# A change to a kernel

A Trainium2 kernel in raw Bass. Each change is traced through the code before it is run; then its result is given, and at the end why.

## The inputs

The reference program's inputs, by name, type and shape:

~~~text
L0_attn_x: float32 [2, 2048, 256]
L0_attn_Wq: float32 [256, 256]
L0_attn_bq: float32 [256]
L0_attn_Wk: float32 [256, 256]
L0_attn_bk: float32 [256]
L0_attn_Wv: float32 [256, 256]
L0_attn_bv: float32 [256]
L0_attn_Wo: float32 [256, 256]
L0_attn_bo: float32 [256]
L0_ffn_gamma_x: float32 [256]
L0_ffn_gamma_slot: float32 [256]
L0_ffn_slot_embeds: float32 [8, 128, 256]
L0_ffn_w1: float32 [256, 1024]
L0_ffn_w2: float32 [1024, 256]
L0_c: float32 [2, 256]
L0_wmod: float32 [256, 1536]
L1_attn_ln_gamma: float32 [256]
L1_attn_ln_beta: float32 [256]
L1_attn_W_in: float32 [256, 1160]
L1_attn_b_in: float32 [1160]
L1_attn_A_log: float32 [8]
L1_attn_D_skip: float32 [8]
L1_attn_dt_bias: float32 [8]
L1_attn_W_out: float32 [512, 256]
L1_attn_b_out: float32 [256]
L1_ffn_gate_w: float32 [16, 256]
L1_ffn_Wg: float32 [16, 512, 256]
L1_ffn_Wu: float32 [16, 512, 256]
L1_ffn_Wd: float32 [16, 256, 512]
L1_ffn_Ws_g: float32 [512, 256]
L1_ffn_Ws_u: float32 [512, 256]
L1_ffn_Ws_d: float32 [256, 512]
L1_c: float32 [2, 256]
L1_wmod: float32 [256, 1536]
~~~

## The kernel

This version passes the check below. Parts that the changes do not touch are left out, as marked.

~~~python
import concourse.bass as bass
from concourse import mybir
from contextlib import ExitStack
F32 = mybir.dt.float32
BF16 = mybir.dt.bfloat16
I32 = mybir.dt.int32
ALU = mybir.AluOpType
FR = mybir.dt.float32r
ACT = mybir.ActivationFunctionType
AX = mybir.AxisListType.X
P = 128
B, T, C = 2, 2048, 256
CH = C // P
NTB = T // P
NT = B * NTB
GT = 4
GW = GT * P
NG = NTB // GT
NMOD = 6
SA, CA, GA, SB, CB, GB = range(NMOD)
# ... lines 21 to 23 left out
E, SL = 8, 128
# ... lines 25 to 42 left out
def exact_matmul(nc, out, ah, al, bh, bl, start, stop):
    nc.tensor.matmul(out, ah, bh, start=start, stop=False)
    nc.tensor.matmul(out, al, bh, start=False, stop=False)
    return nc.tensor.matmul(out, ah, bl, start=False, stop=stop)
# ... lines 47 to 56 left out
def finish_stats(nc, chain, powed, m, n0, n1, eps=LN_EPS):
# ... lines 58 to 60 left out
    def vector():
        dve.tensor_tensor(mean, st[:, :, 1], st[:, :, 4], ALU.add).then_inc(chain, 1)
        dve.tensor_tensor(tmp, st[:, :, 1], st[:, :, 4], ALU.subtract).then_inc(chain, 1)
# ... lines 64 to 74 left out
def attention(nc, m, w):
    scale = float(C) ** -0.5
    with ExitStack() as ctx:
        sb, ps, sem = setup(nc, ctx)
        SLOTS = NG + 1
# ... lines 80 to 95 left out
        RING = 3
# ... lines 97 to 102 left out
        keys0 = nc.alloc_sbuf_tensor_at("o_keys0", [P, CH, SLOTS * GW], F32, offset=kh_at)
        keys1 = nc.alloc_sbuf_tensor_at("o_keys1", [P, CH, SLOTS * GW], F32, offset=kl_at)
        vals0 = nc.alloc_sbuf_tensor_at("o_vals0", [P, SLOTS * GT, C], F32, offset=vh_at)
        vals1 = nc.alloc_sbuf_tensor_at("o_vals1", [P, SLOTS * GT, C], F32, offset=vl_at)
# ... lines 107 to 112 left out
        rows = [vals0[0:B, GT + k, :] for k in range(GT)] + [vals1[0:B, GT + k, :] for k in range(2)]
        cs0 = vals1[:, GT + 2:2 * GT, :].rearrange("p k (b n) -> p k b n", b=B)
        by_two = lambda v: v.rearrange("p (k c) -> p k c", k=CH)
        raw_wvo, wvo = by_two(keys1[:, 0, second_slot]), by_two(keys1[:, 1, second_slot])
        bo, vbb = keys0[:, 0, GW:GW + C], by_two(keys0[:, 0, GW + C:2 * GW])
        kbb, sgn = by_two(keys0[:, 1, GW:GW + C]), keys0[:, 1, GW + C:2 * GW]
        m.area_at, m.seh_at = kh_at, hs_at
        m.seh = nc.alloc_sbuf_tensor_at("o_seh", [P, CH, NS], FR, offset=hs_at)
# ... lines 121 to 126 stand in the diff
        pS = ps("b_pS", [P, T])
        pT = ps("b_pT", [P, RING, GW])
        pO = ps("b_pO", [P, C])
        names = ("centred normed weighed summed along rowed s_ready top_done lifted nmax_done exp_done t_ready hi_done lo_done "
                 "pv_done rden_done x_done part_done ones_set shaped c_in slots_in fold_in qk_in silu spread_out fold_ps raw_done small_ps "
                 "small_done gated v_high v_low sgn stats stat_chain powed vrow_sum gated_rows stored opened squared clamped "
# ... lines 133 to 137 left out
        wm_in = [[sem(f"b_wm_in{l}{c}") for c in range(NMOD // 2)] for l in range(2)]
# ... lines 139 to 144 left out
        bank = [n % 2 * (T // 2) if short[n] else 0 for n in range(NT)]
# ... lines 146 to 180 left out
        at = {j: i for i, j in enumerate(jobs)}
# ... lines 182 to 203 left out
        def mod_in(i, src, which):
            part = src[:, which * C:(which + 1) * C]
# ... lines 206 to 212 left out
        def _(sp):
# ... lines 214 to 228 left out
            for k in range(NMOD):
                sp.dma_start(m.mod_dram[1][:, k, :], rows[k]).then_inc(s["stored"], 16)
            sp.wait_ge(s["stored"], 16 * NMOD)
# ... lines 232 to 237 stand in the diff
            nc.gpsimd.memset(m.ident[:], 0.0).then_inc(s["ones_set"], 1)
            nc.gpsimd.memset(m.mask[:], 0.0).then_inc(s["ones_set"], 1)
# ... lines 240 to 251 left out
            def value_row(b):
                pool.wait_ge(s["raw_done"], 3)
# ... lines 254 to 282 left out
            for i, n in enumerate(row_steps):
                some = slice(row_tiles[n][0], row_tiles[n][-1] + 1)
                pool.wait_ge(s["row_clamped"], i + 1)
                nc.gpsimd.tensor_tensor(ssx[:, some], ssx[:, some], m.neghalf[:, some], ALU.pow).then_inc(s["row_powed"], 1)
        @block.tensor
        def _(pe):
# ... lines 289 to 292 left out
            def modulation(job):
# ... lines 294 to 302 left out
                last.then_inc(s["t_ready"], 1)
            def key_in_query(job):
# ... lines 305 to 309 left out
                last.then_inc(s["t_ready"], 1)
# ... lines 311 to 327 left out
            def turn(job):
# ... lines 329 to 335 left out
                last.then_inc(s["t_ready"], 1)
            def turn_embeddings(job):
# ... lines 338 to 342 left out
                last.then_inc(s["t_ready"], 1)
            def query(job):
# ... lines 345 to 350 left out
                last.then_inc(s["t_ready"], 1)
            def value(job):
# ... lines 353 to 360 left out
                last.then_inc(s["t_ready"], 1)
            def scores(n):
# ... lines 363 to 366 left out
                if n == 0:
                    pe.wait_ge(s["raw_done"], 3)
                    pe.wait_ge(s["small_done"], 1)
                    pe.wait_ge(s["shaped"], 2)
                if n >= 2 or n and not alone:
                    pe.wait_ge(s["exp_done"], n - 1 if alone else n)
# ... lines 373 to 392 left out
            def weighted(job):
# ... lines 394 to 398 left out
                for j in range(width(n, g) // P):
                    keys = slice(j * P, (j + 1) * P)
# ... lines 401 to 419 left out
        def _(act):
            def high(job):
                kind, p, o = job
# ... lines 423 to 515 left out
        def _(dve):
# ... lines 517 to 548 left out
            def low(job):
                kind, p, o = job
# ... lines 551 to 600 left out
                nc.vector.tensor_scalar(nmax[:, two], lifted[:, two], along[:, t:t + 1], -scale, ALU.subtract, ALU.mult).then_inc(s["nmax_done"], 1)
# ... lines 602 to 613 left out
            def stats(p):
# ... lines 615 to 621 left out
                nc.vector.tensor_tensor(tmp, st[:, :, 1], st[:, :, 4], ALU.subtract).then_inc(s["stat_chain"], 1)
# ... lines 623 to 629 left out
            def weights_low(b):
                dve.wait_ge(s["v_high"], b + 1)
                nc.vector.tensor_tensor(m.wvol[:, b], wvo, m.wvoh[:, b].bitcast(F32), ALU.subtract).then_inc(s["v_low"], 1)
            def output_weights():
                dve.wait_ge(s["raw_done"], 1)
# ... lines 635 to 648 left out
            def centre(t):
                dve.wait_ge(half_powed, 1)
                nc.vector.scalar_tensor_tensor(out=m.xn[t], in0=m.x[:, t, :], scalar=m.mean[:, t:t + 1], in1=m.mod[:, 0, CB, :],
                                               op0=ALU.subtract, op1=ALU.mult).then_inc(s["row_centred"], 1)
# ... lines 653 to 656 left out
            def clamp(tiles):
                dve.wait_ge(s["row_squared"], tiles[-1] + 1)
                some = ssx[:, tiles[0]:tiles[-1] + 1]
                nc.vector.tensor_scalar(some, some, 1e-24, None, ALU.max).then_inc(s["row_clamped"], 1)
# ... lines 661 to 719 left out
HID = 4 * C
HT = HID // P
# ... lines 722 to 731 left out
def soft_mixture(nc, m, w):
    with ExitStack() as ctx:
        sb, ps, sem = setup(nc, ctx)
        KB = 1024
        placed = lambda name, shape, offset, dt=F32: nc.alloc_sbuf_tensor_at("d_" + name, shape, dt, offset=offset)
        gx, sl, junk = m.mod[:, 1, GA, :], m.mod[:, 0, GA, :], m.mod[:, 0, GA, :]
        eT = [m.mod[:, b, SA:CA + 1, :].rearrange("p k c -> p (k c)") for b in range(2)]
        ES = E // SH
        PW = C + 1
        raw = [sb("d_raw0", [P, T])]
# ... lines 742 to 745 left out
        part = sb("d_part", [P, 2, NG])
        neg = sb("d_neg", [P, HEADS])
        assert nc.sbuf_base <= m.area_at
        area = m.area_at
        xn, seh, sel, top = m.xn, m.seh, m.sel, placed("top", [P, T], m.seT_at)
        xTh, xTl_at = placed("xTh", [P, CH, T], area + 44 * KB, FR), area + 64 * KB
        xTl = placed("xTl", [P, CH, T], xTl_at, FR)
        w1, w2 = placed("w1", [P, CH, HID], xTl_at), placed("w2", [P, HT, C], xTl_at + CH * HID * 4)
        w1l = placed("w1l", [P, CH, HID], xTl_at, FR)
        slots_lows = [placed(f"slots_low{a}", [P, CH, 512], at, FR) for a, at in enumerate((sp0_at, area + 136 * KB))]
        w1h = placed("w1h", [P, CH, HID], area + 44 * KB, FR)
        slots_high = [placed(f"slots_high{a}", [P, CH, 512], area + (52 + 4 * a) * KB, FR) for a in range(SH)]
# ... lines 758 to 766 stand in the diff
        m.winh, m.winl = placed("winh", [P, CH, DT0], kept, FR), placed("winl", [P, CH, DT0], kept + W_BYTES, FR)
        m.cs = placed("cs", [P, NT, 4, HEADS], kept + 2 * W_BYTES)
        m.upto, cumT, m.after, m.ones = [placed(n, [P, P], kept + 22 * KB + k * KB // 2) for k, n in enumerate(("upto", "cumT", "after", "ones"))]
        m.bias, m.u0 = placed("bias", [P, DT0], kept + 24 * KB), placed("u0", [P, B, CH, P], kept + 29 * KB)
        m.etot = placed("etot", [STATE, NT, HEADS], kept + 31 * KB)
        m.wogl, m.wogh = placed("wogl", [P, B, INNER // P, C], kept + 32 * KB, FR), placed("wogh", [P, B, INNER // P, C], kept + 40 * KB, FR)
        assert 2 * W_BYTES + 4 * KB == 22 * KB and DT0 * 4 <= 5 * KB
        first_h, first_l = [placed(n, [P, CH, P], area + k * KB, FR) for k, n in enumerate(("first_h", "first_l"))]
# ... lines 775 to 782 left out
        pT = ps("d_pT", [P, 2, GW])
        pO = ps("d_pO", [P, 2, 512])
# ... lines 785 to 799 left out
        ust = free[:, 40:40 + 24].rearrange("p (a t s) -> p a t s", a=2, t=2)
        umv = free[:, 64:64 + 8].rearrange("p (a t s) -> p a t s", a=2, t=2)
        urs, unb = free[:, 72:76].rearrange("p (a t) -> p a t", a=2), free[:, 76:80].rearrange("p (a t) -> p a t", a=2)
# ... lines 803 to 809 stand in the diff
                 "win_in winh winl wout_in gates_in wog wogh ones_set shaped bias_in bb_in u0_in "
                 "vectors_in f_exp f_u f_chain f_log f_dA f_cum f_sums f_kept f_turned f_cumT f_out").split()
        s = {n: sem("d_" + n) for n in names}
        u_out = [sem(f"d_u_out{k}") for k in range(2)]
        block = ctx.enter_context(nc.Block())
        last_vector, last_gpsimd = finish_stats(nc, s["stat_chain"], s["stat_powed"], m, NTB, NT)
        HALF = T // 2
# ... lines 817 to 824 left out
        def bank(b, et, g):
            return (b * E + et) * NG + g + 1
        turn_at = {q: q + 1 for q in range(PAIRS - 1)}
        dt_at = {q: q + 2 for q in range(PAIRS - 2)}
        seq = []
# ... lines 830 to 841 left out
        at = {k: n for n, k in enumerate(seq)}
# ... lines 843 to 845 left out
        def decay_cols(k):
            a, z, _ = DECAYS[k]
            return slice(0, (z - a) * HEADS)
        def by_head(k, v):
            return v[:, decay_cols(k)].rearrange("p (t h) -> p t h", h=HEADS)
        def decay_tiles(k):
            return slice(*DECAYS[k][:2])
# ... lines 853 to 865 stand in the diff
                sp.dma_start(w2[:], w["w2"].rearrange("(h p) n -> p h n", p=P)).then_inc(s["w_in"], 16)
            def state_mods(b):
                sp.dma_start(umod[b][:], m.mod_dram[1][b, SA:GA + 1, :].partition_broadcast(P)).then_inc(s["mods_in"], 16)
                sp.dma_start(ubout[b][:], w["b_out"].partition_broadcast(P)).then_inc(s["mods_in"], 16)
            def turned_out(b, q):
                await_copy(sp, at[b, "u", q, 0])
                cols = slice((b * NTB + 2 * q) * P, (b * NTB + 2 * q + 2) * P)
# ... lines 873 to 876 left out
                sp.wait_ge(s["tops_in"], 32 * b + 16)
                sp.dma_start(top[:], m.tops_dram.rearrange("t n -> (t n)").partition_broadcast(P)).then_inc(s["tops_in"], 16)
# ... lines 879 to 884 stand in the diff
            sp.dma_start(uwdt, w["W_in"][:, DT0:PROJ].rearrange("(h p) n -> p h n", p=P)).then_inc(s["small_in"], 16)
            sp.dma_start(ugb, w["ln_cols"]).then_inc(s["small_in"], 16)
# ... lines 887 to 896 left out
            sp.wait_ge(s["t_ready"], at[1, "slots", E - 1, 0] + 1)
# ... lines 898 to 908 left out
            sp.dma_start(m.x[:, NTB:NT, :], m.x_dram).then_inc(s["x_back"], 16)
# ... lines 910 to 926 left out
            for q in range(PAIRS):
# ... lines 928 to 932 left out
                if q == 1:
                    sp.wait_ge(u_out[0], 16 * (PAIRS // 2 + 1))
                    for b in range(B):
                        sp.dma_start(m.u0[:, b], m.uT_dram[:, :, b * T:b * T + P]).then_inc(s["u0_in"], 16)
# ... lines 937 to 946 left out
        def _(pool):
# ... lines 948 to 969 left out
            for b in range(B):
# ... lines 971 to 976 left out
                pool.wait_ge(s["h_ready"], (b + 1) * SH * HT)
                for a in range(SH):
                    nc.gpsimd.memset(sp_[a][:].rearrange("p (e c) -> p e c", c=PW)[:, :, C:PW], 1.0).then_inc(s["ones_done"], 1)
            pool.wait_ge(s["sl_ready"], B * E)
# ... lines 981 to 988 left out
            state_rows(1)
        @block.vector
# ... lines 991 to 1002 stand in the diff
                                                   op0=ALU.subtract, op1=ALU.mult).then_inc(s["centred"], 1)
                for k in range(GT):
# ... lines 1005 to 1008 left out
            def first_weights_low(k):
                dve.wait_ge(s["xT_high"], part_no["w1", k])
                nc.vector.tensor_tensor(w1l[:, k], w1[:, k], w1h[:, k].bitcast(F32), ALU.subtract).then_inc(s["xT_low"], 1)
            def slots_low(a):
                dve.wait_ge(s["xT_high"], part_no["slots", a])
                nc.vector.tensor_tensor(slots_lows[a][:], slotsT[a], slots_high[a][:].bitcast(F32), ALU.subtract).then_inc(s["xT_low"], 1)
            def second_weights_low(k):
                js = slice(k * HT // 2, (k + 1) * HT // 2)
                dve.wait_ge(s["xT_high"], part_no["w2", k])
                nc.vector.tensor_tensor(w2l[:, js], w2[:, js], w2h[:, js].bitcast(F32), ALU.subtract).then_inc(s["xT_low"], 1)
            def hidden_low(a, j):
                dve.wait_ge(s["xT_high"], part_no["hid", a * HT + j])
                nc.vector.tensor_tensor(hid_low[:, j], hid[:, j], hid_high[j][:].bitcast(F32), ALU.subtract).then_inc(s["xT_low"], 1)
# ... lines 1022 to 1024 left out
            def rows(b, g):
                dve.wait_ge(s["powed"], g + 1)
                if g == 0:
                    dve.wait_ge(s["sl_ready"], b * E)
                for k in range(GT):
                    nc.vector.scalar_tensor_tensor(out=xn[g * GT + k], in0=hg[:, g % 2, k, :], scalar=ss[:, g % 2, k:k + 1],
                                                   in1=gx, op0=ALU.mult, op1=ALU.mult).then_inc(s["xn_done"], 1)
            def turned_low(b, g):
                n = b * NG + g + 1
                cols = slice(g * GW, (g + 1) * GW)
                dve.wait_ge(s["xT_high"], n + (SPLIT if b else 0))
# ... lines 1036 to 1046 stand in the diff
                nc.vector.tensor_scalar(nmax[:, et % 2:et % 2 + 1], nmax[:, et % 2:et % 2 + 1], -1.0, None,
                                        ALU.mult).then_inc(s["nmax_done"], 1)
            def tops(b, et):
                dve.wait_ge(s["raw_done"], bank(b, et, NG - 1))
                if et > 1:
                    dve.wait_ge(s["top_done"], b * (E - 1) + et - 1)
                nc.vector.tensor_tensor(top[:], raw[0][:] if et == 1 else top[:], raw[et][:], ALU.max).then_inc(s["top_done"], 1)
            def copy_t(b, key):
                n = at[(b,) + key]
                dve.wait_ge(s["t_ready"], n + 1)
                kind, et, g = key
                if kind == "exp":
                    nc.vector.tensor_copy(eT[g % 2], pT[:, n % 2]).then_inc(s["t_copied_d"], 1)
                else:
                    nc.vector.tensor_copy(slotsT[et // ES][:, :, et % ES * P:(et % ES + 1) * P],
                                          pT[:, n % 2, 0:C].rearrange("p (h n) -> p h n", h=CH)).then_inc(s["t_copied_d"], 1)
            def scale_slots(b, et):
                n = b * E + et + 1
                r = rsum[:, et % 2:et % 2 + 1]
                dve.wait_ge(s["exp_done"], n)
                nc.vector.reciprocal(r, esum[:, et % 2:et % 2 + 1]).then_inc(s["rsum_done"], 1)
                dve.wait_ge(s["rsum_done"], n)
                dve.wait_ge(s["sl_ready"], n)
                if et:
                    dve.wait_ge(s["t_ready"], at[b, "slots", et - 1, 0] + 1)
                nc.vector.tensor_scalar(sl, pO[:, et % 2, 0:C], r, None, ALU.mult).then_inc(s["sl_scaled"], 1)
            def row_tops(b, h):
                dve.wait_ge(s["mt_ready"], b * 3 + h + 1)
                nc.vector.tensor_reduce(rmax[:, h * NH:(h + 1) * NH], pT[:].rearrange("p s (t n) -> p (s t) n", n=P), AX, ALU.max).then_inc(s["rmax_done"], 1)
            def keep_tops(b):
                dve.wait_ge(s["mt_ready"], b * 3 + 3)
                nc.vector.tensor_copy(token_tops, pT[0:NTB, 0, 0:P]).then_inc(s["tops_kept"], 1)
            def shift(b, e):
                if e == 0:
                    dve.wait_ge(s["tops_in"], 32 * (b + 1))
                nc.vector.tensor_tensor(raw[e][:], raw[e][:], top[:], ALU.subtract).then_inc(s["shifted"], 1)
            def processed(b, e):
                dve.wait_ge(s["y_ready"], b * E + e + 1)
                nc.vector.tensor_tensor(proc[e][:, 0:C], pO[:, e % 2, 0:C], m.mod[:, b, GB, :], ALU.mult).then_inc(s["y_done"], 1)
            def update(b, t):
# ... lines 1087 to 1089 left out
                nc.vector.reciprocal(r, pO[:, t % 2, C:PW]).then_inc(s["crs_done"], 1)
                dve.wait_ge(s["crs_done"], n)
                nc.vector.scalar_tensor_tensor(out=xt, in0=pO[:, t % 2, 0:C], scalar=r, in1=xt,
                                               op0=ALU.mult, op1=ALU.add).then_inc(s["x_done"], 1)
                dve.wait_ge(s["x_done"], n)
                nc.vector.bn_stats(m.st[:, b * NTB + t, :], xt).then_inc(s["st_done"], 1)
            def row_stats(b, q):
# ... lines 1097 to 1101 left out
                nc.vector.tensor_tensor(tmp, st[:, :, 1], st[:, :, 4], ALU.subtract).then_inc(s["u_chain"], 1)
# ... lines 1103 to 1109 left out
            def state_rows(b, q):
# ... lines 1111 to 1119 left out
                for k in range(2):
                    t = b * NTB + 2 * q + k
                    nc.vector.scalar_tensor_tensor(out=h[:, k], in0=m.x[:, t, :], scalar=m.mean[:, t:t + 1], in1=umod[b][:, CA],
                                                   op0=ALU.subtract, op1=ALU.mult).then_inc(s["u_cent"], 1)
# ... lines 1124 to 1141 left out
            def step_sizes(b, q):
                n = at[b, "dt", q, 0]
                dve.wait_ge(s["t_ready"], n + 1)
                dve.wait_ge(s["u_bias"], 1)
                nc.vector.tensor_tensor(m.dt[:, b * NTB + 2 * q:b * NTB + 2 * q + 2, :], pT[:, n % 2, 0:2 * HEADS].rearrange("p (t h) -> p t h", h=HEADS),
                                        over(ubdt, 2), ALU.add).then_inc(s["t_copied_d"], 1)
            def input_low(k):
                dve.wait_ge(s["winh"], k + 1)
                nc.vector.tensor_tensor(m.winl[:, k], win[k][:], m.winh[:, k].bitcast(F32), ALU.subtract).then_inc(s["winl"], 1)
# ... lines 1151 to 1160 left out
            def first_low():
                dve.wait_ge(s["winh"], CH + 2)
                nc.vector.tensor_tensor(first_l[:], m.u0[:, 0], first_h[:].bitcast(F32), ALU.subtract).then_inc(s["winl"], 1)
# ... lines 1164 to 1208 left out
            def residual(q, part):
# ... lines 1210 to 1214 left out
                if part == 1:
                    dve.wait_ge(s["u_last"], n + 1)
                    nc.vector.tensor_tensor(h, h, over(umod[1][:, GA], 2), ALU.mult).then_inc(s["u_last"], 1)
                if part == 2:
                    dve.wait_ge(s["u_last"], n + 2)
                    nc.vector.tensor_tensor(xq, xq, h, ALU.add).then_inc(s["u_last"], 1)
            for g in range(NG):
# ... lines 1222 to 1227 stand in the diff
                    nc.vector.tensor_tensor(ubdt, ubdt, ubdt2, ALU.add).then_inc(s["u_bias"], 1)
                for et in range(E):
                    if not b and et:
# ... lines 1231 to 1245 stand in the diff
                    scale_slots(b, et)
                    if et:
                        copy_t(b, ("slots", et - 1, 0))
                    if b and et == E - 1:
                        step_sizes(0, et - 2)
                    if et == E - 1:
                        copy_t(b, ("slots", et, 0))
# ... lines 1253 to 1345 left out
        def _(act):
# ... lines 1347 to 1353 left out
            def turned_high(b, g):
                act.wait_ge(s["xT_ready"], b * NG + g + 1)
                nc.scalar.copy(xTh[:, :, g * GW:(g + 1) * GW], staged(b, g)).then_inc(s["xT_high"], 1)
            def first_weights_high(k):
                act.wait_ge(s["w_in"], 32)
                act.wait_ge(s["l_ready"], bank(0, E - 1, NG - 1))
                nc.scalar.copy(w1h[:, k], w1[:, k]).then_inc(s["xT_high"], 1)
            def slots_high_of(a):
                await_copy(act, at[0, "slots", (a + 1) * ES - 1, 0])
# ... lines 1363 to 1369 stand in the diff
                nc.scalar.copy(hid_high[j][:], hid[:, j]).then_inc(s["xT_high"], 1)
            def exps(b, et):
                n = b * E + et + 1
                act.wait_ge(s["nmax_done"], n)
                if n >= 3:
                    act.wait_ge(s["sl_ready"], n - 2)
                nc.scalar.activation(work[:, et % 2], raw[et][:], ACT.Exp, bias=nmax[:, et % 2:et % 2 + 1],
                                     accum_out=esum[:, et % 2:et % 2 + 1]).then_inc(s["exp_done"], 1)
            def keep(b, et, g):
                act.wait_ge(s["l_ready"], bank(b, et, g))
                cols = slice(g * GW, (g + 1) * GW)
                nc.scalar.copy(raw[et][:, cols], pL[:, cols]).then_inc(s["raw_done"], 1)
# ... lines 1382 to 1388 stand in the diff
                    act.wait_ge(s["y_ready"], b * E + a * ES)
                nc.scalar.activation(hid[:, j, :], pL[:, j % 4 * 512:(j % 4 + 1) * 512], ACT.Gelu).then_inc(s["h_done"], 1)
            def weights(b, e):
                act.wait_ge(s["shifted"], b * E + e + 1)
                nc.scalar.activation(raw[e][:], raw[e][:], ACT.Exp).then_inc(s["p_done"], 1)
            def state_normed(b, q):
                n = b * PAIRS + q
                act.wait_ge(s["u_nb"], n + 1)
                if n >= 2:
                    act.wait_ge(s["t_ready"], at[(n - 2) // PAIRS, "u", (n - 2) % PAIRS, 0] + 1)
# ... lines 1399 to 1402 left out
            def state_turned(b, q):
                n, i = b * PAIRS + q, at[b, "u", q, 0]
                act.wait_ge(s["t_ready"], i + 1)
                act.wait_ge(s["small_in"], 64)
                if n >= 2:
                    act.wait_ge(u_out[q % 2], 16 * (n // 2))
                    act.wait_ge(s["t_ready"], at[(n - 2) // PAIRS, "dt", (n - 2) % PAIRS, 0] + 1)
# ... lines 1410 to 1412 left out
                last.then_inc(s["t_copied_a"], 1)
            def input_high():
                for k in range(CH):
                    act.wait_ge(s["win_in"], 32 * CH)
                    act.wait_ge(s["sl_ready"], B * E)
                    nc.scalar.copy(m.winh[:, k], win[k][:]).then_inc(s["winh"], 1)
                act.wait_ge(s["vectors_in"], 16)
                nc.scalar.activation(neg[:], neg[:], ACT.Exp).then_inc(s["winh"], 1)
            def output_high():
                for b in range(B):
                    act.wait_ge(s["wog"], 2 * (b + 1))
                    nc.scalar.copy(m.wogh[:, b], wog[b][:]).then_inc(s["wogh"], 1)
            def first_high():
                act.wait_ge(s["u0_in"], 16 * B)
                nc.scalar.copy(first_h[:], m.u0[:, 0]).then_inc(s["winh"], 1)
# ... lines 1428 to 1445 left out
            for g in range(NG):
                turned_high(0, g)
# ... lines 1448 to 1455 stand in the diff
                            keep(b, et + 1, g)
                    copy_t(b, et, 0)
# ... lines 1458 to 1463 stand in the diff
                        for k in range(CH):
                            first_weights_high(k)
# ... lines 1466 to 1510 left out
                    decay_sums(1)
        @block.tensor
# ... lines 1513 to 1519 stand in the diff
                    pe.wait_ge(s["xT_low"], 1)
                for h in range(CH):
                    for k in range(GT):
                        last = nc.tensor.transpose(staged(b, g)[:, h, k * P:(k + 1) * P], xn[g * GT + k][:, h * P:(h + 1) * P], m.ident[:])
                last.then_inc(s["xT_ready"], 1)
            def logits_of(et, g):
                for k in range(CH):
                    of, cols = slice(et * P, (et + 1) * P), slice(g * GW, (g + 1) * GW)
                    last = exact_matmul(nc, pL[:, cols], seh[:, k, of], sel[:, k, of], xTh[:, k, cols], xTl[:, k, cols], k == 0, k == CH - 1)
                return last
            def logits(b, et, groups):
                for g in groups:
                    pe.wait_ge(s["raw_done"], bank(b, et - 1, g))
                    logits_of(et, g).then_inc(s["l_ready"], 1)
            def transposes(b, key):
                n = at[(b,) + key]
                kind, et, g = key
                if n >= 2:
                    await_copy(pe, n - 2)
                if kind == "exp":
                    for j in range(GT):
                        last = nc.tensor.transpose(pT[:, n % 2, j * P:(j + 1) * P],
                                                   work[:, et % 2, g * GW + j * P:g * GW + (j + 1) * P], m.ident[:])
                else:
                    for h in range(CH):
                        last = nc.tensor.transpose(pT[:, n % 2, h * P:(h + 1) * P], sl[:, h * P:(h + 1) * P], m.ident[:])
# ... lines 1546 to 1554 stand in the diff
                n = b * SH * HT + a * HT + j
                if a or j >= 4:
                    pe.wait_ge(s["h_done"], n - 3)
                dst, of = pL[:, j % 4 * 512:(j % 4 + 1) * 512], slice(j * P, (j + 1) * P)
# ... lines 1559 to 1567 left out
            def outputs(b, et):
                if et >= 2:
                    pe.wait_ge(s["y_done"], b * E + et - 1)
                of = slice(et % ES * P, (et % ES + 1) * P)
                for j in range(HT):
                    if b:
                        last = nc.tensor.matmul(pO[:, et % 2, 0:C], hid[:, j, of], w2[:, j, :], start=j == 0, stop=j == HT - 1)
                    else:
                        if et % ES == 0:
                            pe.wait_ge(s["xT_low"], part_no["hid", et // ES * HT + j])
# ... lines 1578 to 1580 left out
            def turn_tops(b, h):
                if h == 0:
                    await_copy(pe, at[b, "slots", E - 1, 0])
                    pe.wait_ge(s["top_done"], (b + 1) * (E - 1))
# ... lines 1585 to 1589 left out
            def turn_token_tops(b):
                pe.wait_ge(s["rmax_done"], b * 2 + 2)
                nc.tensor.transpose(pT[0:NTB, 0, 0:P], rmax[:], m.ident[:]).then_inc(s["mt_ready"], 1)
            def combine(b, t):
                if t >= 2:
                    pe.wait_ge(s["x_done"], b * NTB + t - 1)
# ... lines 1596 to 1602 left out
            def state_turn(b, q):
# ... lines 1604 to 1609 left out
                last.then_inc(s["t_ready"], 1)
            def state_steps(b, q):
# ... lines 1612 to 1618 left out
                last.then_inc(s["t_ready"], 1)
            def cumulate(k):
                pe.wait_ge(s["f_dA"], k + 1)
                pe.wait_ge(s["shaped"], 2)
                pe.wait_ge(s["h_done"], B * SH * HT)
# ... lines 1624 to 1633 left out
            for b in range(B):
                for g in range(NG):
                    pe.wait_ge(s["xT_low"], b * (NG + SPLIT) + (NG if b and g >= 2 else g + 1))
                    logits_of(0, g).then_inc(s["l_ready"], 1)
                for et in range(E):
# ... lines 1639 to 1642 left out
                    pe.wait_ge(s["exp_done"], b * E + et + 1)
# ... lines 1644 to 1646 left out
                    if b * E + et >= 2:
                        pe.wait_ge(s["sl_scaled"], b * E + et - 1)
                    if b and et < 2:
                        pe.wait_ge(s["x_done"], b * NTB)
# ... lines 1651 to 1654 left out
                    if et:
                        pe.wait_ge(s["sl_scaled"], b * E + et)
# ... lines 1657 to 1663 left out
                pe.wait_ge(s["sl_scaled"], b * E + E)
                transposes(b, ("slots", E - 1, 0))
                turn_tops(b, 0)
                pe.wait_ge(s["raw_done"], bank(b, E - 1, NG - 1))
# ... lines 1668 to 1674 left out
                if b:
                    pe.wait_ge(s["h_done"], b * SH * HT + HT)
# ... lines 1677 to 1686 left out
                if b:
                    pe.wait_ge(s["h_done"], (b + 1) * SH * HT)
# ... lines 1689 to 1726 left out
EX = 16
# ... lines 1728 to 1734 left out
HB = 4
KB = 1024
# ... lines 1737 to 1747 left out
def state_space(nc, m, w):
    with ExitStack() as ctx:
# ... lines 1750 to 1753 left out
        cs, et = m.csb, m.etb
# ... lines 1755 to 1769 left out
        py, pi, pst, pyT = [ps("g_p" + n, [P, 512]) for n in ("y", "i", "st", "yT")]
# ... lines 1771 to 1781 left out
        pT, pg, pS = pi[:, 0:CH * P], py[:, 0:EX], pst[:, 0:P]
# ... lines 1783 to 2032 left out
        def _(dve):
# ... lines 2034 to 2075 left out
                nc.vector.tensor_tensor(xt, xt, po, ALU.add).then_inc(s["x_done"], 1)
# ... lines 2077 to 2084 left out
            def normalise(r):
                row = hx[:, r % HB, 0:C]
# ... lines 2087 to 2367 left out
def shared_and_choice(nc, m, w, out):
    with ExitStack() as ctx:
# ... lines 2370 to 2379 left out
        area = lambda first, n: m.area[:, first * KB // 4:(first + n) * KB // 4]
# ... lines 2381 to 2397 left out
        stored, x_in = m.stored, [sem(f"i_x_in{k}") for k in range(2)]
# ... lines 2399 to 2403 left out
        CHUNKS = 4
        part = lambda t, c: t[:, c * NTB // CHUNKS:(c + 1) * NTB // CHUNKS]
# ... lines 2406 to 2418 left out
        pT = pI[:].rearrange("p q n -> p (q n)").rearrange("p (h t) -> p h t", h=CH)
# ... lines 2420 to 2626 left out
                v.scalar_tensor_tensor(out=tied, in0=rank, scalar=offset[:], in1=tied, op0=ALU.add, op1=ALU.mult).then_inc(s["placed"], 1)
# ... lines 2628 to 2717 left out
def experts(nc, m, w, out):
    with ExitStack() as ctx:
        sb, ps, sem = setup(nc, ctx)
        NTOK = B * CAP // P
# ... lines 2722 to 2724 left out
        pg, pu, po, pT = ps("k_pg", [P, 2, GW]), ps("k_pu", [P, 2, GW]), ps("k_po", [P, NTOK, C]), ps("k_pT", [P, CH, GW])
# ... lines 2726 to 2762 left out
        def _(act):
            def rows_high(i, k):
                act.wait_ge(s["t_ready"], i * 2 + k + 1)
                nc.scalar.copy(xh[:, k], pT[:]).then_inc(s["xh_done"], 1)
# ... lines 2767 to 2800 left out
        def _(dve):
            def rows_low(i, k):
                dve.wait_ge(s["xh_done"], i * 2 + k + 1)
                nc.vector.tensor_tensor(xl[:, k], pT[:], xh[:, k].bitcast(F32), ALU.subtract).then_inc(s["xl_done"], 1)
                if not early(i):
                    dve.wait_ge(s["eo_done"], i * 2 + k - 1)
                nc.vector.tensor_copy(score[:, k], xe[:, k, :, C:ROW]).then_inc(s["score_kept"], 1)
# ... lines 2808 to 2906 left out
def program(nc, a, out):
# ... lines 2908 to 2911 left out
    m.x_dram = nc.dram_tensor("x_dram", [P, NTB, C], F32).ap()
# ... lines 2913 to 2916 left out
    with ExitStack() as ctx:
        sb, ps, sem = setup(nc, ctx)
        m.x = sb("x", [P, NT, C])
        m.x_at = nc.sbuf_base - NT * C * 4
# ... lines 2921 to 2945 left out
        with ExitStack() as scope:
# ... lines 2947 to 2975 left out
            NTOK, WN = B * CAP // P, CH * FE
# ... lines 2977 to 3027 left out
~~~

## The check

Each version is built for the chip and then run in the instruction-level simulator with its race detector on. The run must end, and the outputs must be finite and agree with the reference within bounds. A version can fail by a data race, a semaphore race, a deadlock, NaN or inf, wrong values, a read of memory that it has not written, or a refusal by the build. The simulator fills memory that was never written with NaN and refuses most reads of bytes that still belong to an earlier tile.

## Change 1, to the kernel above

~~~diff
--- before.py
+++ after.py
@@ -121,6 +121,7 @@
         m.sel = nc.alloc_sbuf_tensor_at("o_sel", [P, CH, NS], FR, offset=q_at)
         tiles_of = lambda v, k: [v[:, k, i * C:(i + 1) * C] for i in range(2)]
         m.xn = [v[:, i, :] for v in (vals0, vals1) for i in range(GT)] + [t for v in (keys0, keys1) for k in range(CH) for t in tiles_of(v, k)]
+        m.xn_parts = [v[:, 0:GT, :] for v in (vals0, vals1)] + [v[:, k, 0:2 * C].rearrange("p (t c) -> p t c", c=C) for v in (keys0, keys1) for k in range(CH)]
         gx, ssx = m.mod[:, 1, GA, :], m.tmp[:, 0:NTB]
         part, top, lifted, nmax = sb("b_part", [P, 2, NG]), sb("b_top", [P, 2]), sb("b_lifted", [P, 2]), sb("b_nmax", [P, 2])
         esum, rden = sb("b_esum", [P, 2]), sb("b_rden", [P, 2])
@@ -232,6 +233,9 @@
             sp.wait_ge(s["gated"], B)
             sp.wait_ge(s["gated_rows"], B)
             sp.dma_start(gx, w["gamma_x"].partition_broadcast(P)).then_inc(s["gx_in"], 16)
+            sp.wait_ge(s["x_done"], NT - NTB // 2)
+            sp.dma_start(m.x_dram[:, NTB // 2:NTB, :], m.x[:, NT - NTB // 2:NT, :]).then_inc(s["stored"], 16)
+            sp.wait_ge(s["stored"], 16 * NMOD + 16)
             sp.wait_ge(s["x_done"], NT)
         @block.gpsimd
         def _(pool):
@@ -758,9 +762,17 @@
         w2l = placed("w2l", [P, HT, C], xTl_at + CH * HID * 4, FR)
         w2h = placed("w2h", [P, HT, C], m.x_at + (NT - HT) * C * 4, FR)
         hid_high = [placed(f"hid_high{j}", [P, 512], area + k * KB, FR) for j, k in enumerate((40, 42, 60, 62, 0, 10, 20, 30))]
+        keys_r = [placed(f"keys{k}r", [P, CH, (NG + 1) * GW], area + 20 * KB * k, FR) for k in range(2)]
+        vals_r = [placed(f"vals{k}r", [P, (NG + 1) * GT, C], area + (40 + 20 * k) * KB, FR) for k in range(2)]
+        low_parts = [v[:, 0:GT, :] for v in vals_r] + [v[:, k, 0:2 * C].rearrange("p (t c) -> p t c", c=C) for v in keys_r for k in range(CH)]
+        part_tiles = [range(0, 4), range(4, 8), range(8, 10), range(10, 12), range(12, 14), range(14, 16)]
+        xn_low = [low_parts[i][:, j, :] for i, some in enumerate(part_tiles) for j in range(len(some))]
+        xn_high = placed("xn_high", [P, NTB, C], m.x_at + NTB * C * 4, FR)
+        high_of = lambda t: (t + NTB // 2) % NTB
+        eTh = [placed(f"eTh{b}", [P, GW], m.x_at + (NT + b * NMOD) * C * 4, FR) for b in range(2)]
         raw += [placed(f"raw{e + 1}", [P, T], area + k * KB) for e, k in enumerate((2, 12, 22, 32, 88, 104, 112))]
         work_at = area + 120 * KB
-        work = placed("work", [P, 2, T], work_at)
+        work, eTl = placed("work", [P, 2, T], work_at), placed("eTl", [P, 2, T], work_at, FR)
         sp_.append(placed("sp1", [P, ES * PW], area + 136 * KB))
         W_BYTES = CH * DT0 * 4
         kept = area + 40 * KB
@@ -803,7 +815,7 @@
         slotsT = [v[:, 0:CH * 512].rearrange("p (k n) -> p k n", k=CH) for v in sp_]
         proc = [v[:, e * PW:(e + 1) * PW] for v in sp_ for e in range(ES)]
         names = ("stat_chain stat_powed centred normed squared clamped powed xn_done xT_ready xT_high xT_low "
-                 "l_ready part_done max_done nmax_done exp_done raw_done top_done t_ready t_copied_a t_copied_d sl_ready rsum_done sl_scaled "
+                 "l_ready part_done max_done nmax_done exp_done raw_done top_done t_ready t_copied_a t_copied_d sl_ready rsum_done sl_scaled e_high "
                  "h_ready h_done y_ready y_done ones_done mt_ready rmax_done tops_kept tops_in shifted p_done o_ready "
                  "crs_done x_done w_in x_out x_back st_done small_in mods_in u_bias u_chain u_pow "
                  "u_cent u_h u_st u_mv u_var u_pow2 u_nb u_un u_add u_gate u_x u_last "
@@ -853,13 +865,17 @@
         def decay_bank(k, j):
             width = (DECAYS[k][1] - DECAYS[k][0]) * HEADS
             return pL[:, k * GW + j * P:k * GW + j * P + width]
-        owner = ["a" if kind == "u" or kind == "exp" and g < 2 else "d" for b, kind, et, g in seq]
+        owner = ["a" if kind == "u" or kind == "exp" and b and g < 2 else "d" for b, kind, et, g in seq]
+        XN_PARTS = len(part_tiles)
+        highs = [("row", 0), ("row", 1), ("exp", 0), ("exp", 1), ("row", 2), ("row", 3), ("exp", 2), ("row", 4), ("row", 5)]
+        highs += [("exp", i) for i in range(3, E * NG)]
+        high_no = {k: n + 1 for n, k in enumerate(highs)}
         nth = [owner[:n + 1].count(o) for n, o in enumerate(owner)]
         def await_copy(engine, n):
             engine.wait_ge(s["t_copied_" + owner[n]], nth[n])
         @block.sync
         def _(sp):
-            sp.dma_start(m.x_dram, m.x[:, NTB:NT, :]).then_inc(s["x_out"], 16)
+            sp.dma_start(m.x_dram[:, 0:NTB // 2, :], m.x[:, NTB:NTB + NTB // 2, :]).then_inc(s["x_out"], 16)
             def feed_forward(b):
                 sp.wait_ge(s["l_ready"], bank(b, E - 1, NG - 1))
                 sp.dma_start(w1[:], w["w1"].rearrange("(h p) n -> p h n", p=P)).then_inc(s["w_in"], 16)
@@ -879,6 +895,9 @@
             feed_forward(0)
             spread_tops(0)
             sp.wait_ge(s["x_out"], 16)
+            sp.wait_ge(s["sl_ready"], E)
+            sp.dma_start(m.x[:, NTB:NT - HT, :], m.x_dram[:, 0:NTB - HT, :]).then_inc(s["x_out"], 16)
+            sp.wait_ge(s["x_out"], 32)
             sp.wait_ge(s["y_ready"], E)
             sp.dma_start(m.x[:, NT - HT:NT, :], m.x_dram[:, NTB - HT:NTB, :]).then_inc(s["x_out"], 16)
             sp.wait_ge(s["normed"], NTB)
@@ -991,12 +1010,13 @@
         def _(dve):
             def modulate(b, g):
                 if g >= 2:
-                    dve.wait_ge(s["xn_done"], (g - 1) * GT)
+                    dve.wait_ge(s["xn_done"], XN_PARTS + (g - 1) * GT)
                 else:
                     dve.wait_ge(s["y_ready"], b * E)
                     dve.wait_ge(s["stat_powed"], 1)
+                    dve.wait_ge(s["x_out"], 32)
                 if g == NG // 2:
-                    dve.wait_ge(s["x_out"], 32)
+                    dve.wait_ge(s["x_out"], 48)
                 for k in range(GT):
                     t = b * NTB + g * GT + k
                     nc.vector.scalar_tensor_tensor(out=hg[:, g % 2, k, :], in0=m.x[:, t, :], scalar=m.mean[:, t:t + 1], in1=m.mod[:, b, CB, :],
@@ -1036,11 +1056,24 @@
                 if b:
                     dve.wait_ge(s["y_ready"], b * E)
                 nc.vector.tensor_tensor(xTl[:, :, cols], staged(b, g), xTh[:, :, cols].bitcast(F32), ALU.subtract).then_inc(s["xT_low"], 1)
+            def bank_maximum(b, et, g):
+                dve.wait_ge(s["raw_done"], bank(b, et, g))
+                nc.vector.reduce_max(part[:, et % 2, g:g + 1], raw[et][:, g * GW:(g + 1) * GW], axis=AX).then_inc(s["part_done"], 1)
             def maxima(b, et):
+                for g in range(NG):
+                    bank_maximum(b, et, g)
+                row_maximum(b, et)
+            def rows_low(i):
+                dve.wait_ge(s["e_high"], high_no["row", i])
+                dve.wait_ge(s["xT_ready"], part_tiles[i][-1] // GT + 1)
+                a, z = high_of(part_tiles[i][0]), high_of(part_tiles[i][-1]) + 1
+                nc.vector.tensor_tensor(low_parts[i], m.xn_parts[i], xn_high[:, a:z].bitcast(F32), ALU.subtract).then_inc(s["xn_done"], 1)
+            def exps_low(et, g):
+                n = at[0, "exp", et, g]
+                dve.wait_ge(s["e_high"], high_no["exp", et * NG + g])
+                nc.vector.tensor_tensor(eTl[:, et % 2, g * GW:(g + 1) * GW], pT[:, n % 2], eTh[g % 2][:].bitcast(F32), ALU.subtract).then_inc(s["t_copied_d"], 1)
+            def row_maximum(b, et):
                 n = b * E + et + 1
-                for g in range(NG):
-                    dve.wait_ge(s["raw_done"], bank(b, et, g))
-                    nc.vector.reduce_max(part[:, et % 2, g:g + 1], raw[et][:, g * GW:(g + 1) * GW], axis=AX).then_inc(s["part_done"], 1)
                 dve.wait_ge(s["part_done"], n * NG)
                 nc.vector.reduce_max(nmax[:, et % 2:et % 2 + 1], part[:, et % 2], axis=AX).then_inc(s["max_done"], 1)
                 dve.wait_ge(s["max_done"], n)
@@ -1222,6 +1255,8 @@
                 turned_low(0, g)
             for b in range(B):
                 maxima(b, 0)
+                if not b:
+                    rows_low(0)
                 if b:
                     row_stats(0, 0)
                     dve.wait_ge(s["small_in"], 64)
@@ -1231,15 +1266,31 @@
                         tops(b, et)
                     if b and 2 <= et < E - 1:
                         step_sizes(0, et - 2)
-                    if et + 1 < E:
+                    if b and et + 1 < E:
                         maxima(b, et + 1)
                     if b and et:
                         state_offset(0, et - 1)
-                    for g in range(2, NG):
-                        copy_t(b, ("exp", et, g))
-                        if not b and et == E - 1:
-                            first_weights_low(g - 2)
+                    if b:
+                        for g in range(2, NG):
+                            copy_t(b, ("exp", et, g))
+                    else:
+                        if et + 1 < E:
+                            for g in range(NG - 1):
+                                bank_maximum(b, et + 1, g)
+                        if et == 0:
+                            rows_low(1)
+                        exps_low(et, 0)
+                        if et + 1 < E:
+                            bank_maximum(b, et + 1, NG - 1)
+                            row_maximum(b, et + 1)
+                        for g in range(1, NG):
+                            exps_low(et, g)
+                            if et == 0 and g + 1 < NG:
+                                rows_low(2 * g)
+                                rows_low(2 * g + 1)
                     if not b and et == E - 1:
+                        for k in range(CH):
+                            first_weights_low(k)
                         slots_low(0)
                     if b and et == E - 1:
                         tops(b, et)
@@ -1363,7 +1414,7 @@
                 nc.scalar.copy(slots_high[a][:], slotsT[a]).then_inc(s["xT_high"], 1)
             def second_weights_high(k):
                 js = slice(k * HT // 2, (k + 1) * HT // 2)
-                act.wait_ge(s["x_out"], 16)
+                act.wait_ge(s["sl_ready"], E)
                 nc.scalar.copy(w2h[:, js], w2[:, js]).then_inc(s["xT_high"], 1)
             def hidden_high(a, j):
                 act.wait_ge(s["h_done"], a * HT + j + 1)
@@ -1382,7 +1433,15 @@
             def copy_t(b, et, g):
                 n = at[b, "exp", et, g]
                 act.wait_ge(s["t_ready"], n + 1)
-                nc.scalar.copy(eT[g % 2], pT[:, n % 2]).then_inc(s["t_copied_a"], 1)
+                if b:
+                    nc.scalar.copy(eT[g % 2], pT[:, n % 2]).then_inc(s["t_copied_a"], 1)
+                else:
+                    nc.scalar.copy(eTh[g % 2][:], pT[:, n % 2]).then_inc(s["e_high"], 1)
+            def rows_high(i):
+                if i >= 2:
+                    act.wait_ge(s["x_out"], 16)
+                a, z = high_of(part_tiles[i][0]), high_of(part_tiles[i][-1]) + 1
+                nc.scalar.copy(xn_high[:, a:z], m.xn_parts[i]).then_inc(s["e_high"], 1)
             def gelu(b, a, j):
                 act.wait_ge(s["h_ready"], b * SH * HT + a * HT + j + 1)
                 if a and j == 0:
@@ -1448,8 +1507,12 @@
             for b in range(B):
                 for g in range(NG):
                     keep(b, 0, g)
+                if not b:
+                    rows_high(0)
                 keep(b, 1, 0)
                 exps(b, 0)
+                if not b:
+                    rows_high(1)
                 for et in range(E):
                     if et + 1 < E:
                         for g in range(0 if et else 1, NG - 1):
@@ -1458,6 +1521,11 @@
                     if et + 1 < E:
                         keep(b, et + 1, NG - 1)
                     copy_t(b, et, 1)
+                    for g in range(NG if b else 2, NG):
+                        if et == 0:
+                            rows_high(2 * g - 2)
+                            rows_high(2 * g - 1)
+                        copy_t(b, et, g)
                     if et + 1 < E:
                         exps(b, et + 1)
                     elif not b:
@@ -1513,7 +1581,7 @@
         def _(pe):
             def turn(b, g):
                 if b:
-                    pe.wait_ge(s["xn_done"], (g + 1) * GT)
+                    pe.wait_ge(s["xn_done"], XN_PARTS + (g + 1) * GT)
                     if g >= 2:
                         pe.wait_ge(s["xT_low"], NG + SPLIT + g - 1)
                 elif g == NG - 1:
@@ -1546,9 +1614,16 @@
                 last.then_inc(s["t_ready"], 1)
             def slots(b, et, g):
                 await_copy(pe, at[b, "exp", et, g])
+                if not b and et == 0:
+                    pe.wait_ge(s["xn_done"], (1, 2, 4, 6)[g])
                 for j in range(GT):
-                    last = nc.tensor.matmul(pO[:, et % 2, 0:C], eT[g % 2][:, j * P:(j + 1) * P], xn[g * GT + j],
-                                            start=g == 0 and j == 0, stop=g == NG - 1 and j == GT - 1)
+                    t, of = g * GT + j, slice(j * P, (j + 1) * P)
+                    begin, end = t == 0, t == NTB - 1
+                    if b:
+                        last = nc.tensor.matmul(pO[:, et % 2, 0:C], eT[g % 2][:, of], xn[t], start=begin, stop=end)
+                    else:
+                        last = exact_matmul(nc, pO[:, et % 2, 0:C], eTh[g % 2][:, of], eTl[:, et % 2, t * P:(t + 1) * P],
+                                            xn_high[:, high_of(t)], xn_low[t], begin, end)
                 if g == NG - 1:
                     last.then_inc(s["sl_ready"], 1)
             def hidden(b, a, j):
~~~

### Trace

**1. Hunks in order.**
- Attention: adds `m.xn_parts`, six views of the same bytes as `m.xn`.
- Attention sync queue: stores `m.x[:, 24:32]` to `m.x_dram[:, 8:16]` after `x_done` 24, on `stored`.
- Mixture placements: `keys_r`, `vals_r`, `low_parts`, `xn_low` over the `xn` bytes; `xn_high` over `m.x[16:32]`; `eTh` over `mod`; `eTl` over `work`.
- New semaphore `e_high`; `owner` gives every b=0 exp copy to "d"; `highs` numbers the ACT roundings.
- Sync: the first store covers tiles 16..23; there are two reloads, taking `x_out` to 32 and 48.
- DVE: `modulate` waits move; `maxima` is split; `rows_low` and `exps_low` are added; the loop is reordered.
- ACT: `second_weights_high` waits on `sl_ready`; `copy_t` changes and `rows_high` is added; groups 2 and 3 of b=0 move here.
- PE: `turn` is offset by `XN_PARTS`; `slots` uses `exact_matmul` for b=0.

**2. Do the views name the same bytes?** `m.xn` lists vals0 tiles 0..3, vals1 0..3, keys0 k=0 (two tiles), keys0 k=1, then keys1 twice. `part_tiles` is 4, 4, 2, 2, 2, 2, the same sequence. A keys tensor is 2·5·512·4 = 20 KB, so k steps 10 KB and its tiles lie at area+0, 10, 20, 30 KB. Vals lie at +40 and +60 KB. The raw buffers at 2, 12, 22, 32 KB and `xTh` at 44 KB leave exactly these holes, and `hid_high` uses the same offsets. The assignments of `vh_at` and the rest are left out, but the printed layout agrees with them. Parts 0 and 1 are [128,4,256], the others [128,2,256], and `xn_high[:, a:z]` matches each.

**3. Rotation of `xn_high`.** `high_of(t) = (t+8)%16`. Part 0 gives 8..12, part 1 gives 12..16, part 2 gives 0..2, part 5 gives 6..8. No slice wraps. Parts 0 and 1 therefore overwrite `m.x[24:32]`, and parts 2 to 5 overwrite `m.x[16:24]`. The latter follow `act.wait_ge(s["x_out"], 16)`, by which the full DMA increment has arrived and its source has been read. The former have no wait in the mixture and rest on the attention store, whose completion is awaited by `sp.wait_ge(s["stored"], 16 * NMOD + 16)` before that stage ends.

**4. Is the attention store early?** It waits for 24 of 32 `x_done` and reads tiles 24..31. If tiles finish as 0..31, the wait covers 0..23 only and the store races with the updates. If batch 1 runs from its last tile down, 24 counts are batch 0 plus tiles 31..24, exactly the slice. The lines holding the tile order are left out. What is printed is the rotation, which puts the first parts in the upper half, and the remaining half (16..23) being stored only after `x_done` NT. Both fit a descending batch 1, and in an ascending order the rotation would serve nothing. No printed line contradicts the count, so this stays an open risk rather than a finding.

**5. `e_high` numbering.** ACT issues rows 0, rows 1, exp(0,0), exp(0,1), rows 2, rows 3, exp(0,2), rows 4, rows 5, exp(0,3), then et=1 and so on. `highs` is the same list, numbers 1..10 and onward. One engine makes every increment, in order.

**6. In-place lows of the rows.** `rows_low(i)` overwrites `xn`, which the PE turn reads. It waits on `xT_ready` 1, 2, 3, 3, 4, 4; turn g reads tiles 4g..4g+3, so each reader is finished. ACT's read finished by `e_high`. PE waits `(1, 2, 4, 6)[g]`: tiles 0..3 need part 0, 4..7 part 1, 8..11 parts 2 and 3, 12..15 parts 4 and 5. DVE issues the parts 0..5 in that order, so the counts hold.

**7. In-place lows of the exponents.** `eTl[:, et%2, g]` overwrites the `work` columns that transpose (et, g) read. DVE follows `e_high`, which follows `t_ready` of that transpose. For et up to 5 the next writer is `exps(et+2)`, with n = et+3, waiting `sl_ready` et+1, which is the last matmul of slots et. For b=1, `exps(1,0)` waits 7 and `exps(1,1)` waits 8. Closed against these writers.

**8. `eTh` reuse.** ACT writes `eTh[g%2]` for g=2 while slots g=0 may read it and DVE's subtraction may too. The transpose for n awaits copy n-2, now `t_copied_d` from `exps_low`, so the DVE read is done. The PE read is ordered by the transpose following slots g-2 in PE order, and matmuls complete in program order. The issue lines are left out, but the double buffer and its index are unchanged. Both `eTh` are 2 KB and equal `mod[:, b, 0:2]` if `mod` follows `x`; that allocation is left out.

**9. PSUM.** ACT then DVE read the same `pT` bank. Would they collide? `e_high` orders them, ACT's next exp uses the other bank, and PE's rewrite of this bank awaits `t_copied_d`. `exps_low` has only one PSUM input. The Trainium skill's PSUM page requires guarding by bank and quadrant, and this does.

**10. Order of `t_copied_d`.** DVE now does exp 0, 1, 2, 3, then slots et-1. The old order already had exp 2, 3 before slots et-1, so `nth` agrees wherever `seq` puts exp 0 and 1 ahead, as it must for ascending g.

**11. Deadlock at et=0.** DVE takes bank maxima g=0..2 (ACT keeps g=1, 2 before copy 0), then `rows_low(1)` and `exps_low(0,0)`. Bank maximum 3 needs `keep(1,3)`, which ACT does between copy 0 and copy 1. Row maximum and `exps_low(0,1)` follow. ACT's rows 2, 3 need only the DMA. Transpose 2 needs copy 0; transpose 3 needs copy 1. `exps(0,1)` on ACT needs `nmax_done` 2, already issued by DVE. A middle trip, et=3, has the same shape without rows. At et=7 there are no maxima; the copies finish, then w1 and slots lows run in the unchanged `xT_low` order. No cycle appears.

**12. Reloads.** After `sl_ready` 8, tiles 16..23 return; all PE reads of `xn_high` are over. DVE waits 32, and tiles 24..31 come after `y_ready`, when `w2h` has been used; `g == 2` waits 48. Each `x_out` DMA is issued after the prior count is awaited, so counts do not mix. `second_weights_high` writes 24..31 after `sl_ready` 8, and its feeding copies precede it on ACT.

**13. `xn_done`.** Six increments come first, then four per b=1 group. `modulate` uses 6+(g-1)·4 and `turn` uses 6+(g+1)·4. Both match.

**14. Operands.** All four operands of `exact_matmul` are FR tensors, written as FR by ACT or DVE. Start and stop fall on t=0 and t=15 only, 256 columns in one bank.

**15. Weighing.** No certain fault was found. The riskiest access is the early store of `m.x[:, 24:32]`; a wrong tile order there would be a data race, yet the rotation argues for the matching order. The riskiest access that closes in print is `eTl` over `work`, closed against the next `exps` by `act.wait_ge(s["sl_ready"], n - 2)`. The forecast is that the version passes.

Verdict before the run: it passes the check (chance of passing: 77 in 100).

### Result

The version passed the check. It also gave the right result on a Trainium2 chip.

## Why change 1 passed

A near version read memory that it had not written, or went out of bounds:

~~~text
RuntimeError: Attempt to read data for sbuf tensor d_vals0r_4987 (id: 93) accessed memory that's potentially conflicting with
  - o_vals0_51 (line 105, 
~~~

From that version to this one:

~~~diff
--- before.py
+++ after.py
@@ -122,4 +122,5 @@
         tiles_of = lambda v, k: [v[:, k, i * C:(i + 1) * C] for i in range(2)]
         m.xn = [v[:, i, :] for v in (vals0, vals1) for i in range(GT)] + [t for v in (keys0, keys1) for k in range(CH) for t in tiles_of(v, k)]
+        m.xn_parts = [v[:, 0:GT, :] for v in (vals0, vals1)] + [v[:, k, 0:2 * C].rearrange("p (t c) -> p t c", c=C) for v in (keys0, keys1) for k in range(CH)]
         gx, ssx = m.mod[:, 1, GA, :], m.tmp[:, 0:NTB]
         part, top, lifted, nmax = sb("b_part", [P, 2, NG]), sb("b_top", [P, 2]), sb("b_lifted", [P, 2]), sb("b_nmax", [P, 2])
@@ -867,4 +868,7 @@
         owner = ["a" if kind == "u" or kind == "exp" and b and g < 2 else "d" for b, kind, et, g in seq]
         XN_PARTS = len(part_tiles)
+        highs = [("row", 0), ("row", 1), ("exp", 0), ("exp", 1), ("row", 2), ("row", 3), ("exp", 2), ("row", 4), ("row", 5)]
+        highs += [("exp", i) for i in range(3, E * NG)]
+        high_no = {k: n + 1 for n, k in enumerate(highs)}
         nth = [owner[:n + 1].count(o) for n, o in enumerate(owner)]
         def await_copy(engine, n):
@@ -1061,11 +1065,11 @@
                 row_maximum(b, et)
             def rows_low(i):
-                dve.wait_ge(s["e_high"], i + 1)
+                dve.wait_ge(s["e_high"], high_no["row", i])
                 dve.wait_ge(s["xT_ready"], part_tiles[i][-1] // GT + 1)
                 a, z = high_of(part_tiles[i][0]), high_of(part_tiles[i][-1]) + 1
-                nc.vector.tensor_tensor(low_parts[i], low_parts[i].bitcast(F32), xn_high[:, a:z].bitcast(F32), ALU.subtract).then_inc(s["xn_done"], 1)
+                nc.vector.tensor_tensor(low_parts[i], m.xn_parts[i], xn_high[:, a:z].bitcast(F32), ALU.subtract).then_inc(s["xn_done"], 1)
             def exps_low(et, g):
                 n = at[0, "exp", et, g]
-                dve.wait_ge(s["e_high"], XN_PARTS + et * NG + g + 1)
+                dve.wait_ge(s["e_high"], high_no["exp", et * NG + g])
                 nc.vector.tensor_tensor(eTl[:, et % 2, g * GW:(g + 1) * GW], pT[:, n % 2], eTh[g % 2][:].bitcast(F32), ALU.subtract).then_inc(s["t_copied_d"], 1)
             def row_maximum(b, et):
@@ -1438,5 +1442,5 @@
                     act.wait_ge(s["x_out"], 16)
                 a, z = high_of(part_tiles[i][0]), high_of(part_tiles[i][-1]) + 1
-                nc.scalar.copy(xn_high[:, a:z], low_parts[i].bitcast(F32)).then_inc(s["e_high"], 1)
+                nc.scalar.copy(xn_high[:, a:z], m.xn_parts[i]).then_inc(s["e_high"], 1)
             def gelu(b, a, j):
                 act.wait_ge(s["h_ready"], b * SH * HT + a * HT + j + 1)
~~~

The two new readers of the old rows are where this could most easily break. `vals_r` and `keys_r` place new tensors over bytes that attention wrote as `vals0`, `vals1`, `keys0` and `keys1`. The check refuses most reads of bytes that still belong to an earlier tensor, as the section on the check states, and the message names such a pair.

In the near version `rows_high` reads `low_parts[i].bitcast(F32)` and `rows_low` reads it as input. For part 0 that is `d_vals0r`, whose bytes still belong to `o_vals0`, the pair the message names. The likely first reader is ACT's `rows_high(0)`, since `rows_low(0)` waits for `e_high`.

The passing version adds `m.xn_parts`, views built on the old tensors, and both readers take `m.xn_parts[i]`. Only the output goes to `low_parts[i]`. PE then reads `xn_low`, the name DVE wrote, after `(1, 2, 4, 6)[g]`.

The near version also has flat `e_high` counts. With the printed ACT order, `exps_low(0, 0)` would wait for 7. The seventh increment is exp 2, whose transpose awaits that very copy: a likely deadlock, not run. The wait of `rows_low(2)` for 3 names exp 0's increment, not its own, although in DVE order it would come only after the waits for 7 and 8. `high_no` gives 3 and 5 instead.

The trace in hindsight. The forecast was right. Steps 5 and 6 decided most of it: the `e_high` numbering and the order of the in-place subtraction both recount correctly. One reason in step 9 is false as a general statement: "ACT's next exp uses the other bank". The DVE order puts slots et-1 after exp 3, so for et from 1 to 6 of b=0 the next exp after exp 3 is two places on and uses the same `pT` bank. The conclusion stands, because the transpose that refills the bank awaits `t_copied_d` from `exps_low`, and ACT waits for that transpose. Step 2 compared bytes and shapes only and did not ask under which name ACT and DVE read them, the risk that the near version's run exposes; step 15 therefore ranked other accesses higher. Steps 2, 4, 8 and 10 rested partly on left-out lines, and step 4 on a guess from the rotation. The pass settles step 4's doubt for the checker: no race was reported on the early store of `m.x[:, NT - NTB // 2:NT, :]`. Correct output on the chip agrees but does not prove that order.

To carry over. When a change places a new tensor over live bytes to rewrite them in place, check that every read before the rewrite uses the name that wrote them, and every read after it uses the new name. When one semaphore counts two interleaved kinds of compute work on one engine, number its waits from the actual issue order.
